# Earlier start for the first tile: weight loading split in two, load groups and tile order rearranged, a separate DVE opening step, and a reordered ACT start-up

A Trainium2 kernel in raw Bass, reviewed for correctness before it was run.

## The reference

~~~python
import numpy as np
import jax
import jax.numpy as jnp
def _softmax(x, axis=-1):
    return jax.nn.softmax(x, axis=axis)
def _gelu(x):
    return jax.nn.gelu(x, approximate=True)
def _silu(x):
    return jax.nn.silu(x)
def _sigmoid(x):
    return jax.nn.sigmoid(x)
def _layernorm(x, axis=-1, eps=1e-05):
    m = jnp.mean(x, axis=axis, keepdims=True)
    v = jnp.var(x, axis=axis, keepdims=True)
    return (x - m) / jnp.sqrt(v + eps)
def _scatter_add(tgt, idx, src, axis=0):
    return tgt.at[idx].add(src)
def _segment_sum(src, seg, n):
    return jax.ops.segment_sum(src, seg, n)
kernel_name = 'mk_rec_standalone_d1_rec_r8_6adf0b'
def setup_inputs(seed: int=0):
    np.random.seed(seed)
    _w = jnp.asarray
    def _rec_inputs():
        import jax
        import jax.numpy as jnp
        _rk = jax.random.key(seed)
        r_x = -0.000611745 + 1.00059 * jax.random.normal(jax.random.fold_in(_rk, 1), (512, 39, 64), jnp.float32)
        return r_x
    r_x = _rec_inputs()
    def _L0_rec_setup():
        import jax, jax.numpy as jnp
        import numpy as np
        B, M, D = (1024, 39, 64)
        H1, H2 = (128, 128)
        def _cin_forward(x, Ws):
            x0 = x
            h = x
            outs = []
            for W in Ws:
                h = jnp.einsum('bid,bjd,ijh->bhd', x0, h, W)
                outs.append(h)
            out = jnp.concatenate(outs, axis=1)
            return out.sum(axis=-1)
        key = jax.random.key(seed)
        kx, k0, k1 = jax.random.split(key, 3)
        x = jax.random.normal(kx, (B, M, D), dtype=jnp.float32)
        W0 = jax.random.uniform(k0, (M, M, H1), minval=-0.05, maxval=0.05, dtype=jnp.float32)
        W1 = jax.random.uniform(k1, (M, H1, H2), minval=-0.05, maxval=0.05, dtype=jnp.float32)
        return {'x': x, 'W0': W0, 'W1': W1}
    _L0_rec_all = _L0_rec_setup()
    _L0_rec_in = {k: v for k, v in _L0_rec_all.items() if k in ('W0', 'W1')}
    del _L0_rec_all
    return {'r_x': r_x, 'L0_rec_W0': _L0_rec_in['W0'], 'L0_rec_W1': _L0_rec_in['W1']}
def reference(r_x, L0_rec_W0, L0_rec_W1):
    import jax
    import jax.numpy as jnp
    def _L0_rec_ref(x, W0, W1):
        import jax, jax.numpy as jnp
        import numpy as np
        B, M, D = (1024, 39, 64)
        H1, H2 = (128, 128)
        def _cin_forward(x, Ws):
            x0 = x
            h = x
            outs = []
            for W in Ws:
                h = jnp.einsum('bid,bjd,ijh->bhd', x0, h, W)
                outs.append(h)
            out = jnp.concatenate(outs, axis=1)
            return out.sum(axis=-1)
        return _cin_forward(x, (W0, W1))
    y = _L0_rec_ref(r_x, L0_rec_W0, L0_rec_W1)
    return y
_drawn_inputs = setup_inputs
def setup_inputs(seed=0):
    import zlib
    import numpy as np
    out = dict(_drawn_inputs(seed))
    spreads = {}
    factors = {}
    for name, (base, spread) in spreads.items():
        noise = np.random.default_rng([zlib.crc32(name.encode()), seed]).standard_normal(out[name].shape)
        drawn = base * np.exp(spread * noise) if base else spread * noise
        out[name] = jnp.asarray(drawn.astype(out[name].dtype))
    for name, factor in factors.items():
        out[name] = (out[name] * factor).astype(out[name].dtype)
    return out
~~~

## The kernel before

This version passed the check below.

~~~python
from contextlib import ExitStack
import concourse.bass as bass
from concourse import mybir
F32 = mybir.dt.float32
F32R = mybir.dt.float32r
ALU = mybir.AluOpType
PRODUCTS = [(0, 2), (2, 4), (4, 0), (0, 1), (2, 3), (1, 3)]
OFFSETS = [[19, 22, 31, 15, 27], [14, 15, 28, 9, 19], [29, 1, 12, 30, 14]]
EXTRA_START = [0, 0, 13, 13, 26]
THIRD = 13
SMALL_PAIRS = (11, 3, 2)
SMALL_SQUARES = [(24, 15), (11, 2)]
LOAD_GROUPS = [(0, 2), (1, 3), (4,)]
FULL = [0, 1, 2]
SPLIT = [3, 4, 5]
LONE = 5
def pair_places(fields):
    extra = 128 - 3 * fields
    groups = [[((k + offset[r]) % fields, (k + offset[s]) % fields) for r, s in PRODUCTS]
              for offset in OFFSETS for k in range(fields)]
    extras = [[(EXTRA_START[r] + m, EXTRA_START[s] + m) for r, s in PRODUCTS[:LONE]] for m in range(extra)]
    first, thirds, width = SMALL_PAIRS
    small = [((first + m * THIRD + e) % fields, (first + (m + 1) * THIRD + e) % fields)
             for m in range(thirds) for e in range(width)]
    small += [(start + m, start + m) for start, n in SMALL_SQUARES for m in range(n)]
    every = [frozenset(pair) for row in groups + extras for pair in row] + [frozenset(pair) for pair in small]
    assert len(every) == len(set(every)) == fields * (fields + 1) // 2
    return groups, extras, small
def cin_kernel(nc: bass.Bass, x_fields: bass.AP, x_small: bass.AP, x_dims: bass.AP, w_groups: bass.AP, w_extras: bass.AP,
               w_small: bass.AP, w1: bass.AP, out: bass.AP):
    P, PAIRS, FIELDS = x_dims.shape
    HID = w1.shape[2]
    DIM = P // 2
    COLS = 2 * PAIRS * DIM
    STEP = 1024
    STEP_B = STEP // DIM
    STEPS = COLS // STEP
    BANK = 512
    SUBS = STEP // BANK
    PAIRS_B = STEP_B // 2
    PER_BANK = PAIRS_B // 2
    ROUND = P // STEP_B
    ROUNDS = STEPS // ROUND
    NT = 5
    EXTRA = P - 3 * FIELDS
    SMALL = w_small.shape[1]
    SMALL_MIXED = SMALL_PAIRS[1] * SMALL_PAIRS[2]
    NS = len(SPLIT)
    TILES = len(FULL) + NS + 1
    GW = 48
    ONES = FIELDS
    PIECE_STEPS = 4
    PIECE_PAIRS = PIECE_STEPS * PAIRS_B
    QUAD = 32
    W1_PARTS = 3
    assert FIELDS % W1_PARTS == 0
    SQUARE_TILES = [t for t, (r, s) in enumerate(PRODUCTS[:LONE]) if EXTRA_START[r] == EXTRA_START[s]]
    MIXED_TILES = SQUARE_TILES[0]
    assert SQUARE_TILES == list(range(MIXED_TILES, LONE))
    ctx = ExitStack()
    with ctx:
        def sb(name, shape, dt=F32):
            return ctx.enter_context(nc.sbuf_tensor(name, shape, dt))
        def sem(name):
            return ctx.enter_context(nc.semaphore(name))
        operands = sb("operands", [P, 2, NT, STEP])
        small_operands = sb("small_operands", [P, 2, 2, STEP])
        products = sb("products", [P, len(FULL) + 2, STEP])
        full_prod = products[:, 0:len(FULL), :]
        split_prod = products[:, len(FULL):len(FULL) + 2, :]
        split_hi = sb("split_hi", [P, NS, STEP], F32R)
        split_lo = sb("split_lo", [P, NS, STEP], F32R)
        small_prod = sb("small_prod", [P, STEP])
        small_parts = sb("small_parts", [P, 2, STEP], F32R)
        h1 = sb("h1", [P, STEP])
        h1_t = sb("h1_t", [P, PAIRS_B, HID])
        x_turned = sb("x_turned", [P, 2, PIECE_PAIRS, FIELDS])
        x_diag = sb("x_diag", [P, PAIRS_B, 2 * GW])
        gram = sb("gram", [P, FIELDS + 1, P])
        w1_sb = sb("w1_sb", [P, FIELDS, HID])
        w_full = sb("w_full", [P, len(PRODUCTS), HID])
        w_hi = sb("w_hi", [P, NS, HID], F32R)
        w_lo = sb("w_lo", [P, NS, HID], F32R)
        w_small_sum = sb("w_small_sum", [QUAD, HID])
        w_small_parts = sb("w_small_parts", [P, HID], F32R)
        w_back = gram[:, 0:len(PRODUCTS), :]
        w_small_back = gram[0:QUAD, len(PRODUCTS), :]
        ident = sb("ident", [P, P])
        out_sb = sb("out_sb", [P, 2 * HID])
        def bank(name):
            return ctx.enter_context(nc.psum_tensor(name, [P, BANK], F32))
        acc = [[bank(f"acc{p}{s}") for s in range(SUBS)] for p in range(2)]
        h1_t_ps = bank("h1_t_ps")
        out_ps = bank("out_ps")
        gram_ps = [bank("gram_ps0"), bank("gram_ps1")]
        zeroed = sem("zeroed")
        small_zeroed = sem("small_zeroed")
        ident_zeroed = sem("ident_zeroed")
        ident_ready = sem("ident_ready")
        diag_zeroed = sem("diag_zeroed")
        diag_ready = sem("diag_ready")
        w_loaded = sem("w_loaded")
        w_small_loaded = sem("w_small_loaded")
        w_summed = sem("w_summed")
        w_small_summed = sem("w_small_summed")
        w_hi_ready = sem("w_hi_ready")
        w_lo_ready = sem("w_lo_ready")
        w_small_hi_ready = sem("w_small_hi_ready")
        w_small_lo_ready = sem("w_small_lo_ready")
        w1_loaded = sem("w1_loaded")
        operands_loaded = [[sem(f"operands{''.join(map(str, tiles))}_loaded{p}") for p in range(2)]
                           for tiles in LOAD_GROUPS]
        small_operands_loaded = [sem("small_operands_loaded0"), sem("small_operands_loaded1")]
        first_odd_loaded = sem("first_odd_loaded")
        x_turned_loaded = [sem("x_turned_loaded0"), sem("x_turned_loaded1")]
        full_ready = sem("full_ready")
        split_ready = sem("split_ready")
        hi_ready = sem("hi_ready")
        lo_ready = sem("lo_ready")
        small_ready = sem("small_ready")
        small_hi_ready = sem("small_hi_ready")
        small_lo_ready = sem("small_lo_ready")
        tile_done = sem("tile_done")
        h1_ready = sem("h1_ready")
        x_diag_ready = sem("x_diag_ready")
        h1_transposed = sem("h1_transposed")
        h1_t_ready = sem("h1_t_ready")
        gram_done = sem("gram_done")
        gram_ready = sem("gram_ready")
        round_done = sem("round_done")
        round_copied = sem("round_copied")
        out_stored = sem("out_stored")
        ORDER = [("full", 0), ("split", 0), ("full", 1), ("split", 1), ("small", 0), ("split", 2), ("full", 2)]
        PLACE = {what: n for n, what in enumerate(ORDER)}
        def tiles_through(n, what):
            return n * TILES + PLACE[what] + 1
        def load_group_dmas(tiles):
            return 3 * len(tiles) + sum(EXTRA_START.index(EXTRA_START[r]) == r for r in tiles)
        def loads_through(n, s, dmas):
            return (n - s % 2) * (8 * dmas) + 16 * dmas
        SMALL_DMAS = 2
        block = ctx.enter_context(nc.Block())
        def load_small(eng, done, n, s):
            c0 = n * STEP
            for copy in range(2):
                at = (s % 2) * 2 * QUAD + copy * QUAD
                eng.dma_start(small_operands[at:at + SMALL, (s // 2) % 2, :, :], x_small[:, :, bass.ds(c0, STEP)])\
                    .then_inc(done, 16)
        def rows_for(row, rows, c0, times):
            return x_fields[row:row + rows, bass.ds(c0, STEP)].unsqueeze(1).broadcast_to((rows, times, STEP))
        @block.gpsimd
        def _(pool):
            pool.wait_ge(zeroed, 2)
            for dst, way, mixed in ((w_full, 0, LONE), (w_back, 1, MIXED_TILES)):
                pool.dma_start(dst[0:3 * FIELDS, :, :], w_groups[way]).then_inc(w_loaded, 16)
                pool.dma_start(dst[3 * FIELDS:P, 0:mixed, :], w_extras[way, :, 0:mixed, :]).then_inc(w_loaded, 16)
            nc.gpsimd.memset(ident[:, :], 0.0).then_inc(ident_zeroed, 1)
            pool.wait_ge(ident_zeroed, 1)
            nc.gpsimd.affine_select(out=ident[:, :], in_=ident[:, :], compare_op=ALU.not_equal, fill=1.0, base=0,
                                    pattern=[[-1, P]], channel_multiplier=1).then_inc(ident_ready, 1)
            pool.wait_ge(small_zeroed, 3)
            pool.dma_start(w_small_sum[0:SMALL, :], w_small[0]).then_inc(w_small_loaded, 16)
            pool.dma_start(w_small_back[0:SMALL_MIXED, :], w_small[1, 0:SMALL_MIXED, :]).then_inc(w_small_loaded, 16)
            load_small(pool, first_odd_loaded, 1, 1)
            nc.gpsimd.memset(x_diag[:, :, :], 0.0).then_inc(diag_zeroed, 1)
            pool.wait_ge(diag_zeroed, 1)
            nc.gpsimd.memset(x_diag[0:DIM, :, ONES:ONES + 1], 1.0).then_inc(diag_ready, 1)
            nc.gpsimd.memset(x_diag[DIM:P, :, GW + ONES:GW + ONES + 1], 1.0).then_inc(diag_ready, 1)
            def load_piece(q, parity):
                pool.dma_start(x_turned[:, parity, :, :],
                               x_dims[:, bass.ds(q * (2 * PIECE_PAIRS) + parity * PIECE_PAIRS, PIECE_PAIRS), :])\
                    .then_inc(x_turned_loaded[parity], 16)
            load_piece(0, 0)
            load_piece(0, 1)
            for part in range(W1_PARTS):
                if part:
                    pool.wait_ge(x_diag_ready, 4 * part)
                i0 = part * (FIELDS // W1_PARTS)
                pool.dma_start(w1_sb[:, i0:i0 + FIELDS // W1_PARTS, :],
                               w1[i0:i0 + FIELDS // W1_PARTS].rearrange("i j h -> j i h")).then_inc(w1_loaded, 16)
            with pool.Fori(1, ROUNDS) as q:
                for parity in range(2):
                    pool.wait_ge(x_diag_ready, q * (2 * ROUND) + 2 * ((parity + 1) * PIECE_STEPS - ROUND))
                    load_piece(q, parity)
        @block.sync
        def _(sp):
            def load_group(n, s, group):
                if s >= 2:
                    sp.wait_ge(full_ready, (n - 1) * len(FULL))
                done = operands_loaded[group][s % 2]
                c0 = n * STEP
                for r in LOAD_GROUPS[group]:
                    for g in range(3):
                        a = OFFSETS[g][r]
                        sp.dma_start(operands[g * FIELDS:(g + 1) * FIELDS, s % 2, r, :],
                                     x_fields[a:a + FIELDS, bass.ds(c0, STEP)]).then_inc(done, 16)
                    if EXTRA_START.index(EXTRA_START[r]) == r:
                        same = EXTRA_START.count(EXTRA_START[r])
                        sp.dma_start(operands[3 * FIELDS:P, s % 2, r:r + same, :],
                                     rows_for(EXTRA_START[r], EXTRA, c0, same)).then_inc(done, 16)
            def load_step(n, s, small=True):
                for group in range(len(LOAD_GROUPS)):
                    load_group(n, s, group)
                if small:
                    if s >= 3 and s % 2 == 1:
                        sp.wait_ge(small_ready, n - 1)
                    load_small(sp, small_operands_loaded[((s + 1) // 2) % 2], n + 1, s + 1)
            load_group(0, 0, 0)
            load_group(0, 0, 1)
            sp.wait_ge(small_zeroed, 3)
            load_small(sp, small_operands_loaded[0], 0, 0)
            load_group(0, 0, 2)
            load_step(1, 1)
            load_step(2, 2)
            with sp.Fori(0, ROUNDS - 1) as q:
                for s in range(3, ROUND + 3):
                    load_step(q * ROUND + s, s)
            for s in range(3, ROUND):
                load_step((ROUNDS - 1) * ROUND + s, s, small=s < ROUND - 1)
        def small_halves(s):
            even, odd = slice(0, 2 * QUAD), slice(2 * QUAD, P)
            return (even, odd) if s % 2 == 0 else (odd, even)
        @block.vector
        def _(dve):
            nc.vector.memset(w_full[:, :, :], 0.0).then_inc(zeroed, 1)
            nc.vector.memset(w_back, 0.0).then_inc(zeroed, 1)
            nc.vector.memset(w_small_sum[:, :], 0.0).then_inc(small_zeroed, 1)
            nc.vector.memset(w_small_back, 0.0).then_inc(small_zeroed, 1)
            nc.vector.memset(small_operands[:, :, :, :], 0.0).then_inc(small_zeroed, 1)
            def sum_weights():
                dve.wait_ge(w_loaded, 64)
                nc.vector.tensor_tensor(w_full[:, :, :], w_full[:, :, :], w_back, ALU.add).then_inc(w_summed, 1)
                dve.wait_ge(w_small_loaded, 32)
                nc.vector.tensor_tensor(w_small_sum[:, :], w_small_sum[:, :], w_small_back, ALU.add)\
                    .then_inc(w_small_summed, 1)
            def split_weights():
                dve.wait_ge(w_hi_ready, 1)
                nc.vector.tensor_tensor(w_lo[:, :, :], w_full[:, SPLIT[0]:SPLIT[0] + NS, :], w_hi[:, :, :].bitcast(F32),
                                        ALU.subtract).then_inc(w_lo_ready, 1)
                dve.wait_ge(w_small_hi_ready, 2)
                for at in (QUAD, 3 * QUAD):
                    nc.vector.tensor_tensor(w_small_parts[at:at + QUAD, :], w_small_sum[:, :],
                                            w_small_parts[0:QUAD, :].bitcast(F32), ALU.subtract)\
                        .then_inc(w_small_lo_ready, 1)
            def product(n, s, t):
                r, u = PRODUCTS[t]
                return operands[:, s % 2, r, :], operands[:, s % 2, u, :]
            def full(n, s, j):
                if s >= 1:
                    dve.wait_ge(tile_done, tiles_through(n - 1, ("full", j)))
                a, b = product(n, s, FULL[j])
                nc.vector.tensor_tensor(full_prod[:, j, :], a, b, ALU.mult).then_inc(full_ready, 1)
            def split(n, s, j):
                if s >= 1 or j >= 2:
                    dve.wait_ge(lo_ready, n * NS + max(j - 1, 0))
                a, b = product(n, s, SPLIT[j])
                nc.vector.tensor_tensor(split_prod[:, j % 2, :], a, b, ALU.mult).then_inc(split_ready, 1)
            def low(n, s, j):
                dve.wait_ge(hi_ready, n * NS + j + 1)
                nc.vector.tensor_tensor(split_lo[:, j, :], split_prod[:, j % 2, :], split_hi[:, j, :].bitcast(F32),
                                        ALU.subtract).then_inc(lo_ready, 1)
            def small(n, s):
                if s == 0:
                    dve.wait_ge(first_odd_loaded, 16 * SMALL_DMAS)
                turn = (s // 2) % 2
                dve.wait_ge(small_operands_loaded[turn],
                            (n - s % 4) * (8 * SMALL_DMAS) + 16 * SMALL_DMAS * (1 + turn))
                if s >= 1:
                    dve.wait_ge(small_lo_ready, n)
                nc.vector.tensor_tensor(small_prod[:, :], small_operands[:, (s // 2) % 2, 0, :],
                                        small_operands[:, (s // 2) % 2, 1, :], ALU.mult).then_inc(small_ready, 2)
            def small_low(n, s):
                dve.wait_ge(small_hi_ready, n + 1)
                hi, lo = small_halves(s)
                nc.vector.tensor_tensor(small_parts[lo, s % 2, :], small_prod[hi, :],
                                        small_parts[hi, s % 2, :].bitcast(F32), ALU.subtract).then_inc(small_lo_ready, 1)
            def step(n, s):
                dve.wait_ge(operands_loaded[0][s % 2], loads_through(n, s, load_group_dmas(LOAD_GROUPS[0])))
                full(n, s, 0)
                if s == 0:
                    sum_weights()
                dve.wait_ge(operands_loaded[1][s % 2], loads_through(n, s, load_group_dmas(LOAD_GROUPS[1])))
                split(n, s, 0)
                split(n, s, 1)
                if s == 0:
                    split_weights()
                if s % 2 == 0 and s:
                    small(n, s)
                low(n, s, 0)
                dve.wait_ge(operands_loaded[2][s % 2], loads_through(n, s, load_group_dmas(LOAD_GROUPS[2])))
                full(n, s, 1)
                split(n, s, 2)
                low(n, s, 1)
                if s == 0:
                    small(n, s)
                    low(n, s, 2)
                    small_low(n, s)
                else:
                    small_low(n, s)
                    low(n, s, 2)
                full(n, s, 2)
            step(0, 0)
            step(1, 1)
            with dve.Fori(0, ROUNDS - 1) as q:
                for s in range(2, ROUND + 2):
                    step(q * ROUND + s, s)
            for s in range(2, ROUND):
                step((ROUNDS - 1) * ROUND + s, s)
        @block.scalar
        def _(act):
            act.wait_ge(w_summed, 1)
            nc.scalar.copy(w_hi[:, :, :], w_full[:, SPLIT[0]:SPLIT[0] + NS, :]).then_inc(w_hi_ready, 1)
            act.wait_ge(w_small_summed, 1)
            for at in (0, 2 * QUAD):
                nc.scalar.copy(w_small_parts[at:at + QUAD, :], w_small_sum[:, :]).then_inc(w_small_hi_ready, 1)
            def high(n, s, j):
                act.wait_ge(split_ready, n * NS + j + 1)
                if s >= 1:
                    act.wait_ge(tile_done, tiles_through(n - 1, ("split", j)))
                nc.scalar.copy(split_hi[:, j, :], split_prod[:, j % 2, :]).then_inc(hi_ready, 1)
            def take_h1(n, s):
                act.wait_ge(tile_done, n * TILES)
                if s >= 2:
                    act.wait_ge(h1_transposed, 2 * (n - 1))
                for sub in range(SUBS):
                    nc.scalar.copy(h1[:, sub * BANK:(sub + 1) * BANK], acc[(s - 1) % 2][sub][:, :]).then_inc(h1_ready, 1)
            def spread_x(n, s):
                piece, in_piece = divmod((s - 1) % ROUND, PIECE_STEPS)
                if s == 1:
                    act.wait_ge(diag_ready, 2)
                if in_piece == 0:
                    act.wait_ge(x_turned_loaded[piece], (n - s) * (16 // ROUND) + 16 * ((s - 1) // ROUND + 1))
                if s >= 2:
                    act.wait_ge(gram_done, 2 * (n - 1))
                for parity in range(2):
                    lo = parity * DIM
                    nc.scalar.copy(x_diag[lo:lo + DIM, :, parity * GW:parity * GW + FIELDS],
                                   x_turned[lo:lo + DIM, piece, in_piece * PAIRS_B:(in_piece + 1) * PAIRS_B, :])\
                        .then_inc(x_diag_ready, 1)
            def take_h1_t(n, s, half):
                act.wait_ge(h1_transposed, 2 * n - 1 + half)
                nc.scalar.copy(h1_t[:, half * PER_BANK:(half + 1) * PER_BANK, :],
                               h1_t_ps[:, :].rearrange("p (t j) -> p t j", j=HID)).then_inc(h1_t_ready, 1)
            def take_gram(n, s, half):
                act.wait_ge(gram_done, 2 * n - 1 + half)
                b0 = (s - 1) % ROUND * STEP_B + half * PAIRS_B
                src = gram_ps[half][:, 0:PAIRS_B * GW].rearrange("j (b c) -> j b c", c=GW)[:, :, 0:FIELDS + 1]
                dst = gram[:, :, b0:b0 + PAIRS_B].rearrange("j i b -> j b i")
                nc.scalar.copy(dst, src).then_inc(gram_ready, 1)
            def take_round(q):
                act.wait_ge(round_done, q + 1)
                nc.scalar.copy(out_sb[:, :], out_ps[:, 0:2 * HID]).then_inc(round_copied, 1)
                act.wait_ge(round_copied, q + 1)
                act.dma_start(out[bass.ds(q * P, P), :], out_sb[:, :]).then_inc(out_stored, 16)
            def small_high(n, s):
                act.wait_ge(small_ready, n - s % 2 + 2)
                if s >= 2:
                    act.wait_ge(tile_done, tiles_through(n - 2, ("small", 0)))
                hi, _ = small_halves(s)
                nc.scalar.copy(small_parts[hi, s % 2, :], small_prod[hi, :]).then_inc(small_hi_ready, 1)
            def step(n, s, q=None, lag=True, ahead=True):
                if lag:
                    take_h1(n, s)
                    spread_x(n, s)
                    take_h1_t(n, s, 0)
                if ahead:
                    high(n + 1, s + 1, 0)
                if lag:
                    take_h1_t(n, s, 1)
                if s == ROUND + 1:
                    take_round(q)
                if ahead:
                    high(n + 1, s + 1, 1)
                if lag:
                    take_gram(n, s, 0)
                if ahead:
                    if s >= 0:
                        small_high(n + 1, s + 1)
                    high(n + 1, s + 1, 2)
                    if s < 0:
                        small_high(n + 1, s + 1)
                if lag:
                    take_gram(n, s, 1)
                if s == ROUND + 1:
                    act.wait_ge(out_stored, q * 16 + 16)
            step(-1, -1, lag=False)
            step(0, 0, lag=False)
            step(1, 1)
            with act.Fori(0, ROUNDS - 1) as q:
                for s in range(2, ROUND + 2):
                    step(q * ROUND + s, s, q)
            for s in range(2, ROUND + 1):
                step((ROUNDS - 1) * ROUND + s, s, ahead=s < ROUND - 1)
            take_round(ROUNDS - 1)
            act.wait_ge(out_stored, ROUNDS * 16)
        @block.tensor
        def _(pe):
            def add(n, s, what, passes):
                first, last = PLACE[what] == 0, PLACE[what] == TILES - 1
                if first and s >= 2:
                    pe.wait_ge(h1_ready, 2 * (n - 1))
                for p, (w, z) in enumerate(passes):
                    for sub in range(SUBS):
                        done = nc.tensor.matmul(acc[s % 2][sub][:, :], w, z[:, sub * BANK:(sub + 1) * BANK],
                                                start=first and p == 0, stop=last and p == len(passes) - 1)
                done.then_inc(tile_done, 1)
            def full(n, s, j):
                pe.wait_ge(full_ready, n * len(FULL) + j + 1)
                add(n, s, ("full", j), [(w_full[:, FULL[j], :], full_prod[:, j, :])])
            def split(n, s, j):
                pe.wait_ge(lo_ready, n * NS + j + 1)
                hi, lo = split_hi[:, j, :], split_lo[:, j, :]
                add(n, s, ("split", j), [(w_hi[:, j, :], hi), (w_hi[:, j, :], lo), (w_lo[:, j, :], hi)])
            def small(n, s):
                pe.wait_ge(small_lo_ready, n + 1)
                add(n, s, ("small", 0), [(w_small_parts[:, :], small_parts[:, s % 2, :])])
            def turn_h1(n, s, half):
                if half == 0:
                    pe.wait_ge(h1_ready, 2 * n)
                if s >= 2 or half:
                    pe.wait_ge(h1_t_ready, 2 * (n - 1) + half)
                for t in range(PER_BANK):
                    c0 = half * BANK + t * P
                    done = nc.tensor.transpose(h1_t_ps[:, t * P:(t + 1) * P], h1[:, c0:c0 + P], ident[:, :])
                done.then_inc(h1_transposed, 1)
            def sum_gram(n, s, half):
                pe.wait_ge(h1_t_ready, 2 * n - 1 + half)
                pe.wait_ge(x_diag_ready, 2 * n)
                if s >= 2:
                    pe.wait_ge(gram_ready, 2 * (n - 1) - 1 + half)
                for t in range(PER_BANK):
                    pair = half * PER_BANK + t
                    done = nc.tensor.matmul(gram_ps[half][:, t * 2 * GW:(t + 1) * 2 * GW], h1_t[:, pair, :],
                                            x_diag[:, pair, :], start=True, stop=True)
                done.then_inc(gram_done, 1)
            def end_round(n):
                pe.wait_ge(w1_loaded, 16 * W1_PARTS)
                pe.wait_ge(gram_ready, 2 * n)
                nc.tensor.transpose(out_ps[:, 0:HID], gram[:, ONES, :], ident[:, :])
                for i in range(FIELDS):
                    done = nc.tensor.matmul(out_ps[:, HID:2 * HID], gram[:, i, :], w1_sb[:, i, :],
                                            start=i == 0, stop=i == FIELDS - 1)
                done.then_inc(round_done, 1)
            def step(n, s):
                lag = s >= 1
                if s == 0:
                    pe.wait_ge(w_summed, 1)
                full(n, s, 0)
                if s == 0:
                    pe.wait_ge(w_lo_ready, 1)
                split(n, s, 0)
                full(n, s, 1)
                if lag:
                    turn_h1(n, s, 0)
                if s == ROUND + 1:
                    end_round(n - 1)
                split(n, s, 1)
                if lag:
                    turn_h1(n, s, 1)
                if s == 0:
                    pe.wait_ge(w_small_lo_ready, 2)
                small(n, s)
                if lag:
                    sum_gram(n, s, 0)
                split(n, s, 2)
                if lag:
                    sum_gram(n, s, 1)
                full(n, s, 2)
            step(0, 0)
            pe.wait_ge(ident_ready, 1)
            step(1, 1)
            with pe.Fori(0, ROUNDS - 1) as q:
                for s in range(2, ROUND + 2):
                    step(q * ROUND + s, s)
                pe.wait_ge(round_copied, q + 1)
            for s in range(2, ROUND):
                step((ROUNDS - 1) * ROUND + s, s)
            for half in range(2):
                turn_h1(STEPS, ROUND, half)
            for half in range(2):
                sum_gram(STEPS, ROUND, half)
            end_round(STEPS)
def kernel(r_x, L0_rec_W0, L0_rec_W1):
    import numpy as _np
    import concourse.bacc as _bacc
    from concourse import mybir as _mybir
    from concourse.bass_utils import run_bass_kernel_spmd as _run
    x, w0, w1 = (_np.asarray(a) for a in (r_x, L0_rec_W0, L0_rec_W1))
    batch, fields, dim = x.shape
    by_field = x.transpose(1, 0, 2).reshape(fields, batch * dim)
    groups, extras, small = (_np.array(pairs) for pairs in pair_places(fields))
    def both_ways(pairs):
        return _np.stack([w0[pairs[..., 0], pairs[..., 1]], w0[pairs[..., 1], pairs[..., 0]]])
    laid_out = (("x_fields", _np.concatenate([by_field, by_field])),
                ("x_small", by_field[small]),
                ("x_dims", x.reshape(batch // 2, 2, fields, dim).transpose(1, 3, 0, 2).reshape(2 * dim, batch // 2, fields)),
                ("w_groups", both_ways(groups)), ("w_extras", both_ways(extras)), ("w_small", both_ways(small)),
                ("w1", w1))
    nc = _bacc.Bacc("TRN2", target_bir_lowering=False, num_devices=1)
    arrays, args = {}, []
    for name, a in laid_out:
        a = _np.ascontiguousarray(a)
        arrays[f"in_{name}"] = a
        args.append(nc.dram_tensor(f"in_{name}", a.shape, _mybir.dt.from_np(a.dtype), kind="ExternalInput").ap())
    out_shape = (batch, w0.shape[2] + w1.shape[2])
    args.append(nc.dram_tensor("out", out_shape, _mybir.dt.float32, kind="ExternalOutput").ap())
    cin_kernel(nc, *args)
    r = _run(nc, [arrays], core_ids=[0])
    return r.results[0]["out"]
~~~

## The change

The change aims to shorten the time before the first matmul. Weights of product tile 0 are loaded and summed on their own, before the remaining weights. Operand 4 is loaded ahead of operands 1 and 3, so the two products (0,2) and (2,4) can run first in every step. The opening step gets its own DVE sequence and ACT prologue, which push the small-tile weights and half of the `small_operands` zero fill off the critical path.

~~~diff
--- before.py
+++ after.py
@@ -9,9 +9,9 @@
 EXTRA_START = [0, 0, 13, 13, 26]
 THIRD = 13
 SMALL_PAIRS = (11, 3, 2)
 SMALL_SQUARES = [(24, 15), (11, 2)]
-LOAD_GROUPS = [(0, 2), (1, 3), (4,)]
+LOAD_GROUPS = [(0, 2), (4,), (1, 3)]
 FULL = [0, 1, 2]
 SPLIT = [3, 4, 5]
 LONE = 5
 def pair_places(fields):
@@ -98,8 +98,9 @@
         ident_zeroed = sem("ident_zeroed")
         ident_ready = sem("ident_ready")
         diag_zeroed = sem("diag_zeroed")
         diag_ready = sem("diag_ready")
+        w_first_loaded = sem("w_first_loaded")
         w_loaded = sem("w_loaded")
         w_small_loaded = sem("w_small_loaded")
         w_summed = sem("w_summed")
         w_small_summed = sem("w_small_summed")
@@ -129,9 +130,9 @@
         gram_ready = sem("gram_ready")
         round_done = sem("round_done")
         round_copied = sem("round_copied")
         out_stored = sem("out_stored")
-        ORDER = [("full", 0), ("split", 0), ("full", 1), ("split", 1), ("small", 0), ("split", 2), ("full", 2)]
+        ORDER = [("full", 0), ("full", 1), ("split", 0), ("split", 1), ("small", 0), ("split", 2), ("full", 2)]
         PLACE = {what: n for n, what in enumerate(ORDER)}
         def tiles_through(n, what):
             return n * TILES + PLACE[what] + 1
         def load_group_dmas(tiles):
@@ -149,12 +150,16 @@
         def rows_for(row, rows, c0, times):
             return x_fields[row:row + rows, bass.ds(c0, STEP)].unsqueeze(1).broadcast_to((rows, times, STEP))
         @block.gpsimd
         def _(pool):
+            def load_weights(done, tiles):
+                for dst, way, mixed in ((w_full, 0, LONE), (w_back, 1, MIXED_TILES)):
+                    some = slice(tiles.start, min(tiles.stop, mixed))
+                    pool.dma_start(dst[0:3 * FIELDS, tiles, :], w_groups[way, :, tiles, :]).then_inc(done, 16)
+                    pool.dma_start(dst[3 * FIELDS:P, some, :], w_extras[way, :, some, :]).then_inc(done, 16)
+            load_weights(w_first_loaded, slice(0, 1))
             pool.wait_ge(zeroed, 2)
-            for dst, way, mixed in ((w_full, 0, LONE), (w_back, 1, MIXED_TILES)):
-                pool.dma_start(dst[0:3 * FIELDS, :, :], w_groups[way]).then_inc(w_loaded, 16)
-                pool.dma_start(dst[3 * FIELDS:P, 0:mixed, :], w_extras[way, :, 0:mixed, :]).then_inc(w_loaded, 16)
+            load_weights(w_loaded, slice(1, len(PRODUCTS)))
             nc.gpsimd.memset(ident[:, :], 0.0).then_inc(ident_zeroed, 1)
             pool.wait_ge(ident_zeroed, 1)
             nc.gpsimd.affine_select(out=ident[:, :], in_=ident[:, :], compare_op=ALU.not_equal, fill=1.0, base=0,
                                     pattern=[[-1, P]], channel_multiplier=1).then_inc(ident_ready, 1)
@@ -204,13 +209,13 @@
                 if small:
                     if s >= 3 and s % 2 == 1:
                         sp.wait_ge(small_ready, n - 1)
                     load_small(sp, small_operands_loaded[((s + 1) // 2) % 2], n + 1, s + 1)
-            load_group(0, 0, 0)
-            load_group(0, 0, 1)
+            for group in range(len(LOAD_GROUPS)):
+                load_group(0, 0, group)
             sp.wait_ge(small_zeroed, 3)
             load_small(sp, small_operands_loaded[0], 0, 0)
-            load_group(0, 0, 2)
+            sp.wait_ge(small_zeroed, 4)
             load_step(1, 1)
             load_step(2, 2)
             with sp.Fori(0, ROUNDS - 1) as q:
                 for s in range(3, ROUND + 3):
@@ -221,23 +226,28 @@
             even, odd = slice(0, 2 * QUAD), slice(2 * QUAD, P)
             return (even, odd) if s % 2 == 0 else (odd, even)
         @block.vector
         def _(dve):
-            nc.vector.memset(w_full[:, :, :], 0.0).then_inc(zeroed, 1)
-            nc.vector.memset(w_back, 0.0).then_inc(zeroed, 1)
+            nc.vector.memset(w_full[:, 1:, :], 0.0).then_inc(zeroed, 1)
+            nc.vector.memset(w_back[:, 1:, :], 0.0).then_inc(zeroed, 1)
             nc.vector.memset(w_small_sum[:, :], 0.0).then_inc(small_zeroed, 1)
             nc.vector.memset(w_small_back, 0.0).then_inc(small_zeroed, 1)
-            nc.vector.memset(small_operands[:, :, :, :], 0.0).then_inc(small_zeroed, 1)
+            nc.vector.memset(small_operands[:, 0, :, :], 0.0).then_inc(small_zeroed, 1)
+            dve.wait_ge(w_first_loaded, 64)
+            nc.vector.tensor_tensor(w_full[:, 0, :], w_full[:, 0, :], w_back[:, 0, :], ALU.add).then_inc(w_summed, 1)
             def sum_weights():
                 dve.wait_ge(w_loaded, 64)
-                nc.vector.tensor_tensor(w_full[:, :, :], w_full[:, :, :], w_back, ALU.add).then_inc(w_summed, 1)
+                nc.vector.tensor_tensor(w_full[:, 1:, :], w_full[:, 1:, :], w_back[:, 1:, :], ALU.add)\
+                    .then_inc(w_summed, 1)
+            def sum_small_weights():
                 dve.wait_ge(w_small_loaded, 32)
                 nc.vector.tensor_tensor(w_small_sum[:, :], w_small_sum[:, :], w_small_back, ALU.add)\
                     .then_inc(w_small_summed, 1)
             def split_weights():
                 dve.wait_ge(w_hi_ready, 1)
                 nc.vector.tensor_tensor(w_lo[:, :, :], w_full[:, SPLIT[0]:SPLIT[0] + NS, :], w_hi[:, :, :].bitcast(F32),
                                         ALU.subtract).then_inc(w_lo_ready, 1)
+            def split_small_weights():
                 dve.wait_ge(w_small_hi_ready, 2)
                 for at in (QUAD, 3 * QUAD):
                     nc.vector.tensor_tensor(w_small_parts[at:at + QUAD, :], w_small_sum[:, :],
                                             w_small_parts[0:QUAD, :].bitcast(F32), ALU.subtract)\
@@ -273,47 +283,57 @@
                 dve.wait_ge(small_hi_ready, n + 1)
                 hi, lo = small_halves(s)
                 nc.vector.tensor_tensor(small_parts[lo, s % 2, :], small_prod[hi, :],
                                         small_parts[hi, s % 2, :].bitcast(F32), ALU.subtract).then_inc(small_lo_ready, 1)
+            def await_operands(n, s, group):
+                dve.wait_ge(operands_loaded[group][s % 2], loads_through(n, s, load_group_dmas(LOAD_GROUPS[group])))
             def step(n, s):
-                dve.wait_ge(operands_loaded[0][s % 2], loads_through(n, s, load_group_dmas(LOAD_GROUPS[0])))
+                await_operands(n, s, 0)
                 full(n, s, 0)
-                if s == 0:
-                    sum_weights()
-                dve.wait_ge(operands_loaded[1][s % 2], loads_through(n, s, load_group_dmas(LOAD_GROUPS[1])))
+                await_operands(n, s, 1)
+                full(n, s, 1)
+                await_operands(n, s, 2)
                 split(n, s, 0)
                 split(n, s, 1)
-                if s == 0:
-                    split_weights()
-                if s % 2 == 0 and s:
+                if s % 2 == 0:
                     small(n, s)
                 low(n, s, 0)
-                dve.wait_ge(operands_loaded[2][s % 2], loads_through(n, s, load_group_dmas(LOAD_GROUPS[2])))
-                full(n, s, 1)
                 split(n, s, 2)
                 low(n, s, 1)
-                if s == 0:
-                    small(n, s)
-                    low(n, s, 2)
-                    small_low(n, s)
-                else:
-                    small_low(n, s)
-                    low(n, s, 2)
+                small_low(n, s)
+                low(n, s, 2)
                 full(n, s, 2)
-            step(0, 0)
+            def first_step():
+                await_operands(0, 0, 0)
+                full(0, 0, 0)
+                nc.vector.memset(small_operands[:, 1, :, :], 0.0).then_inc(small_zeroed, 1)
+                await_operands(0, 0, 1)
+                full(0, 0, 1)
+                sum_weights()
+                await_operands(0, 0, 2)
+                split(0, 0, 0)
+                split(0, 0, 1)
+                split_weights()
+                low(0, 0, 0)
+                split(0, 0, 2)
+                low(0, 0, 1)
+                sum_small_weights()
+                small(0, 0)
+                low(0, 0, 2)
+                split_small_weights()
+                small_low(0, 0)
+                full(0, 0, 2)
+            first_step()
             step(1, 1)
             with dve.Fori(0, ROUNDS - 1) as q:
                 for s in range(2, ROUND + 2):
                     step(q * ROUND + s, s)
             for s in range(2, ROUND):
                 step((ROUNDS - 1) * ROUND + s, s)
         @block.scalar
         def _(act):
-            act.wait_ge(w_summed, 1)
+            act.wait_ge(w_summed, 2)
             nc.scalar.copy(w_hi[:, :, :], w_full[:, SPLIT[0]:SPLIT[0] + NS, :]).then_inc(w_hi_ready, 1)
-            act.wait_ge(w_small_summed, 1)
-            for at in (0, 2 * QUAD):
-                nc.scalar.copy(w_small_parts[at:at + QUAD, :], w_small_sum[:, :]).then_inc(w_small_hi_ready, 1)
             def high(n, s, j):
                 act.wait_ge(split_ready, n * NS + j + 1)
                 if s >= 1:
                     act.wait_ge(tile_done, tiles_through(n - 1, ("split", j)))
@@ -373,18 +393,20 @@
                     high(n + 1, s + 1, 1)
                 if lag:
                     take_gram(n, s, 0)
                 if ahead:
-                    if s >= 0:
-                        small_high(n + 1, s + 1)
+                    small_high(n + 1, s + 1)
                     high(n + 1, s + 1, 2)
-                    if s < 0:
-                        small_high(n + 1, s + 1)
                 if lag:
                     take_gram(n, s, 1)
                 if s == ROUND + 1:
                     act.wait_ge(out_stored, q * 16 + 16)
-            step(-1, -1, lag=False)
+            for j in range(NS):
+                high(0, 0, j)
+            act.wait_ge(w_small_summed, 1)
+            for at in (0, 2 * QUAD):
+                nc.scalar.copy(w_small_parts[at:at + QUAD, :], w_small_sum[:, :]).then_inc(w_small_hi_ready, 1)
+            small_high(0, 0)
             step(0, 0, lag=False)
             step(1, 1)
             with act.Fori(0, ROUNDS - 1) as q:
                 for s in range(2, ROUND + 2):
@@ -446,11 +468,13 @@
                 if s == 0:
                     pe.wait_ge(w_summed, 1)
                 full(n, s, 0)
                 if s == 0:
+                    pe.wait_ge(w_summed, 2)
+                full(n, s, 1)
+                if s == 0:
                     pe.wait_ge(w_lo_ready, 1)
                 split(n, s, 0)
-                full(n, s, 1)
                 if lag:
                     turn_h1(n, s, 0)
                 if s == ROUND + 1:
                     end_round(n - 1)
~~~

## The check

The check is the build for the chip, then a run in the instruction-level simulator with its race detector on. The run must end, and the outputs must be finite and agree with the reference within bounds. The ways it can end:

A. it passes
B. a data race: two accesses to the same memory (SBUF, PSUM or DRAM) that nothing orders, a PSUM bank conflict among them
C. a semaphore race: a wait that different increments can meet, or an increment or clear that is not ordered with a wait and can change what the wait sees
D. deadlock or hang: instructions wait on each other for ever, whether the build finds the cycle, the simulator stops, or the run times out
E. NaN or inf turns up in an output or on the way
F. wrong values: finite, but they differ from the reference by more than the check allows
G. a read of memory that was never written or still holds another tile's data, or an access out of bounds
H. the build refuses the kernel: no space, an operand or instruction that the hardware rules do not allow, or a check of the builder such as low-precision accumulation
I. the chip stops the program with an error

## The review, before the run

Constants: 32 steps, 8 per round, 4 rounds, `TILES` = 7, `NS` = 3, `EXTRA` = 11, `SMALL` = 23.

**Tile-0 weights (first risk, since the memset no longer covers them).** `load_weights(w_first_loaded, slice(0, 1))` writes partitions 0–116 and 117–127 of tile 0 in both `w_full` and `w_back`. All 128 rows are defined without a memset. That is four DMAs, 64 increments, and `dve.wait_ge(w_first_loaded, 64)` needs all of them. The memsets cover `1:`, which is disjoint.

**Remaining weights.** `pool.wait_ge(zeroed, 2)` orders the memsets before the DMAs. `some` is 1:5 for `w_full` and 1:3 for `w_back`, so the zero rows of tile 5, and of tiles 3 and 4 in `w_back`, survive. `w_loaded` reaches 64 from its own four DMAs. The separate semaphore stops one batch from satisfying the other's wait.

**w_summed.** Two DVE increments, in order. PE waits 1 before tile 0 and 2 before tile 1; ACT waits 2 before `w_hi`. PE reads `w_full[:, 0, :]` while DVE writes `w_full[:, 1:, :]`, again disjoint. `w_back` and `w_small_back` alias `gram`. ACT waits `w_summed` 2 and `w_small_summed` 1 before it ever reaches `take_gram`.

**small_operands.** Steps 0 and 1 use index 0 and steps 2 and 3 use index 1. Index 0 is zeroed at `small_zeroed` 3, which Pool and SP both await. Index 1 is zeroed at 4, and SP awaits 4 before `load_step(1, 1)`, which issues the step-2 small load. The unloaded rows 23–31 of each quadrant reach DVE through these waits and the load semaphores. `small(2, 2)` waits 64, which is two steps of two DMAs.

**Load groups.** The groups issue 8, 4 and 6 DMAs per step, and `loads_through` scales with each. Extra rows of operands 1 and 3 arrive with group 0 through `same` = 2. Full 0 needs group 0, full 1 needs groups 0 and 1, and the splits come after group 2. Full 2 is still the last operand read, so SP's `full_ready` wait of `(n - 1) * 3` still frees the buffer. All three groups have been awaited by then, so increments of step n+2 cannot satisfy step n.

**Tile order.** PE now runs full 0, full 1, split 0, split 1, small, split 2, full 2, exactly `ORDER`. DVE full 1 waits `(n-1)*7+2` and ACT high 0 waits `(n-1)*7+3`; both follow from `PLACE`. `start` stays on full 0 and `stop` on full 2.

**Deadlock at start-up (least trusted place: `first_step` against the ACT prologue).**
- DVE publishes `w_summed` 2, then splits 0 and 1. ACT copies `w_hi` and runs high 0 and high 1.
- DVE runs low 0, split 2 (`lo_ready` 1) and low 1. ACT runs high 2 at `split_ready` 3.
- DVE sums the small weights, issues `small` and runs low 2 at `hi_ready` 3.
- ACT copies the small weights (`w_small_hi_ready` 2) and runs `small_high` at `small_ready` 2. DVE then finishes `split_small_weights`, `small_low` and full 2.

No wait points backwards. Of SP's loads, the index-1 memset needs only group 0 of step 0, which SP has already issued.

**Steady state.** PE completes full 0, full 1 and split 0 before `turn_h1`. ACT's high for step n+1, between the two `take_h1_t` calls, therefore depends only on PE work ahead of the transposes. At `s == ROUND + 1`, `end_round` needs `gram_ready` 2(n-1), produced in the preceding ACT step. ACT's `small_high` before high 2 matches DVE's `small_low` before low 2.

**Scratch reuse.** `split_prod` reuse is guarded by `lo_ready`. `split_lo` reuse is guarded transitively: low waits `hi_ready`, and high waited on `tile_done`. `small_parts` uses the same pattern. DVE reads of its own earlier results pass through an ACT, Pool or SP wait.

**PSUM and numerics.** The acc, transpose, Gram and output bank guards are unchanged. Only the fp32 accumulation order moves, by rounding amounts. Slices match their DRAM shapes: `[117,1,128]` and `[11,1,128]`, then `[117,5,128]` and `[11,4,128]` or `[11,2,128]`. DVE input pairs still start in the same quadrant.

Chances: A 0.92, B 0.025, C 0.01, D 0.02, E 0.003, F 0.007, G 0.005, H 0.009, I 0.001.

Forecast: A

## The result

The version passed the check.

## Which parts matter

Each of these was run through the same check:

- the change without its part at lines 133 to 156 (from `ORDER = [("full", 0), ("split", 0), ("full", 1), ("split", 1), ("small`) of the kernel before: deadlocked ("DeadlockException: Deadlock detected! / simulate(): machine quiescent with 24 timeline(s) still parked — deadlock: /   core 0 I-1012: parked on SemWait { wait: SyncWait { sync_type: semaphore, id: 106, ant_name: Some("w_first_loaded"), wait_mode: sem_ge_imm, wait_value: Some(64), wait_reg: None }, receive_overhead_ns: 7 }")
- the change without its part at lines 240 to 302 (from `dve.wait_ge(w_small_hi_ready, 2)`) of the kernel before: failed with a data race ("RaceCondition: Single-core race (core 0) / READ(operands) without proper synchronization with prior op WRITE(operands) that updates operands13_loaded0 to 16, but this READ only waited on operands13_loaded0 >= 0. The prior op is SDMA packets on HWDGE queue of SP (qSPDynamicHW) engines 0,1,2,3,4,5,6,7,8,9,10,11,12 (#12 on engine 0). / Prior Instruction I-123 :  SP DMACopy out=[dt.float32@operands_set+1024:[[10240, 39], [1, 1024]]] in=[dt.float32@in_x_fields_set+720896:[[32768, 39], [1, 1024]]] queue=qSPDynamicHW mode=Copy oob_is_err=True cce_op=AluOpType.b")

## Why

The version passed. Two runs with a part left out bear on it directly; the other points rest on reading the code together with the pass.

**Operand loads against the first products.** `LOAD_GROUPS = [(0, 2), (4,), (1, 3)]` makes operands 1 and 3 the last group. `split(n, s, 0)` multiplies operands 0 and 1, so the group 2 wait must come before it. Both `step` and `first_step` do this: group 0, `full` 0, group 1, `full` 1, group 2, then the splits.

The run that kept the old DVE `step` shows the slip. That `step` awaits groups 0 and 1 and then reads operand 1, whose partitions 0–116 are loaded under group 2. The tool reported a READ that "only waited on operands13_loaded0 >= 0". The write starts at `operands_set+1024`, which is parity 0, operand 1. Its source offset 720896 is row 22 (22 × 32768) at column 0, matching `OFFSETS[0][1]` = 22 in step 0.

The counts are 8, 4 and 6 DMAs per step, and `load_group_dmas` recomputes them for the new tuples.

**Tile 0 weights.** Pool issues `load_weights(w_first_loaded, slice(0, 1))`, four DMAs that make 64. DVE, after its first five memsets, waits `dve.wait_ge(w_first_loaded, 64)`.

In the run without lines 133 to 156, Pool's restored block waits for `zeroed` and signals `w_loaded` only. The DVE wait remains and no line increments its semaphore. The tool printed a timeline parked on exactly that wait.

The early DMAs need no memset, because partitions 0–116 and 117–127 of tile 0 are all loaded in both buffers. The memsets now start at `1:`, so they do not touch those bytes. A memset still covering tile 0 would be unordered with the early loads. A first slice reaching tile 3 would include extra rows of `w_back` that no DMA loads, so they would still need a zero fill. Both not run.

**Two stages of `w_summed`.** PE waits for 1 before `full` 0 and for 2 before `full` 1. ACT waits for 2 before copying `w_hi`. Leaving ACT at 1 would let it read tiles 3–5 before their sum (not run).

**Tile order.** `PLACE` is derived from `ORDER`, and PE issues tiles in that order. ACT's `high` for split 0 waits for `(n-1)*7+3`. With the old `ORDER` and the new PE sequence it would wait for `+2`, which is met after `full` 1, before PE reads `split_hi`. That wait alone would then no longer guard `split_hi`; with the new DVE sequence the order would rest on DVE's `full` 1, which would wait for `+3` ahead of `split` 0 (not run). The first left-out run also restored the old `ORDER`, but it stopped on the weights, so this point is not isolated.

**Half of `small_operands` zeroed late.** Step 2 is the first user of index 1. SP issues all step-0 groups, waits for `small_zeroed` 3, loads, waits for 4, and only then runs `load_step(1, 1)`. DVE reaches the index-1 memset after the group 0 wait, which SP has already served. Were SP's wait for 4 placed ahead of the group 0 loads of step 0, SP would wait for DVE's memset and DVE for SP's loads (not run).

**ACT prologue.** All three `high` calls now precede the small-weight copies. DVE issues `split` 2 and `low` 1 before `sum_small_weights`, so `high` 2 does not depend on the small weights.

**Not settled.** Each left-out run shows only its first failure. The second variant also drops the call to `sum_small_weights` and the fourth `small_zeroed` increment, so more would have failed later. No run isolates the ACT prologue or the index-1 memset, and no run shows whether the kernel got faster.

## On a chip

No chip run is shown, so real DMA timing and any gain at start-up stay open. The Trainium skill's "DMA: Bandwidth & Descriptors" says that only the full count shows all data landed; in the code the DVE operand waits ask for the sum of every DMA issued so far on that semaphore, which fits that rule.

## The review in hindsight

The forecast was right. The deciding step was "Full 0 needs group 0, full 1 needs groups 0 and 1, and the splits come after group 2", joined with the counts 8, 4 and 6. The second left-out run broke at exactly that point, on operand 1 of step 0, and the regrouping needed DVE's waits to move with it.

The review also paired the four `w_first_loaded` DMAs with the wait for 64 and showed that tile 0 needs no memset. The first left-out run parks on that wait.

It named `first_step` against the ACT prologue as least trusted and walked the waits in order on both engines. That walk agrees with the pass, though no run isolates it. The claim that `high` depends only on PE work ahead of the transposes also checks out: `split` 0 is the third tile, and PE issues it before `turn_h1`. No real flaw was found in the steps.

## What to carry to other kernels

When load groups are reordered, list for each compute instruction which operands it reads and which groups' semaphores cover them, then check that each of these waits stands ahead of it; a kept old order gave a data race here. When one load batch is split over two semaphores, check that every new wait has a producer that does not itself stand behind that wait and that the increments add up to it; a missing producer hung the first left-out run. A DMA count that feeds a wait should be computed from the same table that issues the DMAs.
